# A change to a kernel

A Trainium2 kernel in raw Bass. Each change is traced through the code before it is run; then its result is given, and at the end why.

## The inputs

From the reference program:

~~~python
kernel_name = 'mk_vit_tower_d1_tok_img768_r4_f00210'
~~~

The reference program's inputs, by name, type and shape:

~~~text
x: float32 [16, 3, 64, 64]
L0_tok_W0: float32 [64, 48]
L0_tok_b0: float32 [64]
L0_tok_W1: float32 [64, 192]
L0_tok_b1: float32 [64]
L0_tok_W2: float32 [64, 768]
L0_tok_b2: float32 [64]
L0_tok_Wf: float32 [192, 192]
L0_tok_bf: float32 [192]
L0_tok_idx0: int32 [4096]
L0_tok_idx1: int32 [1024]
L0_tok_idx2: int32 [256]
L0_attn_W_attn: float32 [192, 576]
L0_attn_b_attn: float32 [576]
L0_attn_W_proj: float32 [192, 192]
L0_attn_b_proj: float32 [192]
L0_ffn_weights_in: float32 [21, 192]
L0_ffn_weights_out: float32 [21, 192]
~~~

## The kernel

This version passes the check below. Parts that the changes do not touch are left out, as marked.

~~~python
import concourse.bass as bass
from concourse import mybir
from contextlib import ExitStack
B, CH, IMG = 16, 3, 64
GP, EMB = 16, 64
D = 3 * EMB
S = IMG * IMG // GP
P = 128
TT = S // P
NT = B * TT
H, HS = 12, 16
HALF = D // 2
F0, F1, F2 = CH, 4 * CH, 16 * CH
T1, T2 = S // 4, S // 16
NODES = 21
NCO = 32
EPS = 1e-5
PARTS = 3
KQ = 6 * HS
KM = KQ + 2
G = 3
HG = H // G
SU = 9
SCALE = 0.25
class Image:
    def __init__(self, pair, off):
        self.pair, self.off = pair, off
        number = off if isinstance(pair, int) else None
        self.first, self.second, self.last = number == 0, number == 1, number == B - 1
    def __add__(self, n):
        return Image(self.pair, self.off + n)
    def __sub__(self, n):
        return Image(self.pair, self.off - n)
    def count(self, per, more=0):
        return self.pair * (2 * per) + (self.off * per + more)
def vit_tower_kernel(nc, x0, x1, x2, ix0, ix1, ix2, w0, w1t, w2t, wft, bcol, bf,
# ... lines 37 to 39 left out
    ALU = mybir.AluOpType
    ACT = mybir.ActivationFunctionType
    AX = mybir.AxisListType
    ctx = ExitStack()
    with ctx:
        def sb(name, shape, dt=fp32):
            return ctx.enter_context(nc.sbuf_tensor(name, shape, dt))
        def sem(name):
            return ctx.enter_context(nc.semaphore(name))
        ID = sb("ID", [P, P])
        CARRY = sb("CARRY", [1, 2])
        IDB = sb("IDB", [P, P], bf16)
        MASKQ = sb("MASKQ", [P, 4, P], bf16)
# ... lines 53 to 55 left out
        WFS = sb("WFS", [EMB, 3, D])
        WA = sb("WA", [HALF, 2, 3 * D])
        WP = sb("WP", [HALF, 2, D])
        WIN = sb("WIN", [HALF, 2, NODES])
        WEX = sb("WEX", [NCO, D])
        BC = sb("BC", [EMB, 3])
        BFB = sb("BFB", [P, D])
        BQK = sb("BQK", [HALF, 4])
        BV = sb("BV", [P, D])
        BP = sb("BP", [P, D])
# ... lines 66 to 68 left out
        CB = sb("CB", [P, D])
        C0 = sb("C0", [GP * F0, D])
        HT = sb("HT", [P, NT, D])
        ST = sb("ST", [P, NT, 6])
        MV = sb("MV", [P, NT, 2])
        VE = sb("VE", [P, NT])
        SD = sb("SD", [P, NT])
        RSTD = sb("RSTD", [P, NT])
        NMR = sb("NMR", [P, NT])
        XN = sb("XN", [P, TT, D])
        XNT = sb("XNT", [HALF, 2, S])
        PART = [sb(f"PART{i}", [HALF, 4, S], bf16) for i in range(PARTS)]
        RES = sb("RES", [HALF, 4, S])
        QS = [sb(f"QS{i}", [KM, H, S], bf16) for i in range(2)]
        KS = [sb(f"KS{i}", [KM, H, S], bf16) for i in range(2)]
        VA = [sb(f"VA{i}", [P, TT, H, 32]) for i in range(2)]
        MX = sb("MX", [P, TT, H])
        MP = sb("MP", [P, G, TT, 2, HG], bf16)
        MT = sb("MT", [2 * HG, G, S], bf16)
        OT = sb("OT", [P, 3, S])
        RC = sb("RC", [P, TT, H])
        ON = sb("ON", [P, TT, D])
        ONT = sb("ONT", [HALF, 2, S])
# ... lines 92 to 94 left out
        CO = sb("CO", [P, NT, NCO])
        with ExitStack() as early:
            tok = lambda name, shape, dt=fp32: early.enter_context(nc.sbuf_tensor(name, shape, dt))
# ... lines 98 to 107 left out
            LH = tok("LH", [P, NT, P])
            RH = tok("RH", [P, B, D])
        PT = sb("PT", [P, SU, 512])
        X2 = sb("X2", [P, 4, D])
        X2T = [sb(f"X2T{i}", [HALF, 2, P]) for i in range(4)]
        LG = sb("LG", [P, NT, NODES])
        GE = sb("GE", [P, NT, NODES])
        SG = sb("SG", [P, NT, NODES])
        NS = sb("NS", [P, NT, NODES])
        RE = sb("RE", [P, NT, 22])
        QQ = sb("QQ", [P, NT, 10])
        COT = [sb(f"COT{i}", [NCO, P]) for i in range(4)]
        OUTS = sb("OUTS", [P, 4, 2 * D])
        BANK = [ctx.enter_context(nc.psum_tensor(f"bank{i}", [P, 512], fp32)) for i in range(8)]
# ... lines 122 to 129 left out
        xn_ok, xt_ps, xnt_ok, qk_ps, p0_ok, r_ok, p1_ok, p2_ok = [
            sem(n) for n in ("xn_ok", "xt_ps", "xnt_ok", "qk_ps", "p0_ok", "r_ok", "p1_ok", "p2_ok")]
        stored, stacked = [sem(f"stored_{w}") for w in "qk"], sem("stacked")
        v_ps, v_ok = sem("v_ps"), sem("v_ok")
        s_ps, max_ok, mh_ok, mp_ok, mt_ps, mt_ok = [
            sem(n) for n in ("s_ps", "max_ok", "mh_ok", "mp_ok", "mt_ps", "mt_ok")]
        st_ps, exp_ok, av_ps, ot_ok, m_in, cut_ok, carried = [sem(n) for n in ("st_ps", "exp_ok", "av_ps", "ot_ok", "m_in", "cut_ok", "carried")]
        t1_ps, rc_ok, on_ok, t2_ps, ont_ok, pj_ps, h2_ok = [
            sem(n) for n in ("t1_ps", "rc_ok", "on_ok", "t2_ps", "ont_ok", "pj_ps", "h2_ok")]
# ... lines 139 to 144 left out
        N_CONST = 16
        S_BANK = [0, 1]
        T_BANK = [2, 3]
        O_BANK = [4, 5]
        MA, MB = 6, 7
# ... lines 150 to 152 left out
        def _(sp):
# ... lines 154 to 167 left out
            sp.dma_start(WP[:, :, :], wp.rearrange("(k p) n -> p k n", k=2)).then_inc(ld_const, 16)
            sp.dma_start(WIN[:, :, :], wint.rearrange("(k p) n -> p k n", k=2)).then_inc(ld_const, 16)
            sp.dma_start(WEX[:, :], wext).then_inc(ld_const, 16)
            sp.dma_start(IDB[:, :], identb).then_inc(ld_const, 16)
            sp.dma_start(MASKQ[:, :, :], maskq.rearrange("q (a k) -> q a k", a=1).broadcast_to([P, 4, P])).then_inc(ld_const, 16)
            sp.wait_ge(act_a, 18)
            for b in range(B):
                r = (b % 8) * T2
                sp.dma_start(RH[GP * F0:GP * F0 + T2, b, :], Z2[r:r + T2, b // 8, :]).then_inc(ld_z2, 16)
            def restack(b, par):
                def fixed(value):
                    return value if isinstance(value, int) else sp.snap(value)
                image, half, whole = fixed(b.count(1)), fixed(b.count(2, 1)), fixed(b.count(2, 2))
                in_dram = fixed(b.count(16 * PARTS, 16 * PARTS))
                view = parts[bass.ds(image, 1), :, :, :, :].rearrange("a n (w m) p s -> (a n) w (m p s)", w=2)
                def store(w, n):
                    sp.wait_ge((p0_ok, p1_ok, p2_ok)[n], half if w == 0 else whole)
                    sp.dma_start(parts[bass.ds(image, 1), n, 2 * w:2 * w + 2, :, :].rearrange("a m p s -> p (a m) s"),
                                 PART[n][:, 2 * w:2 * w + 2, :]).then_inc(stored[w], 16)
                def load(w, dst):
                    sp.wait_ge(stored[w], in_dram)
                    row = 0
                    for n in (3, 2, 1):
                        src = view[0:n, w, :] if w else view[3 - n:4 - n, w, :].broadcast_to([n, H * HS * S])
                        sp.dma_start(dst[row:row + n * HS, :, :].rearrange("r h s -> r (h s)"),
                                     src.rearrange("n (d c) -> n d c", d=HS)).then_inc(stacked, 16)
                        row += n * HS
                store(0, 0)
                store(0, 1)
                store(0, 2)
                store(1, 0)
                load(0, QS[par])
                store(1, 1)
                store(1, 2)
                load(1, KS[par])
            for par in range(2):
                restack(Image(0, par), par)
            with sp.Fori(0, (B - 2) // 2) as i:
                for par in range(2):
                    restack(Image(i, 2 + par), par)
            for k in range(NT // 4):
                sp.wait_ge(o_ok, 2 * k + 2)
                sp.dma_start(out[4 * k * P:(4 * k + 4) * P, :].rearrange("(t p) d -> p t d", p=P),
                             OUTS[:, 2 * (k % 2):2 * (k % 2) + 2, :].rearrange("p a (t d) -> p (a t) d", d=D)).then_inc(out_ok[k % 2], 16)
            for n in range(2):
                sp.wait_ge(out_ok[n], 16 * (NT // 8))
        @block.gpsimd
        def _(pool):
# ... lines 216 to 227 left out
            for i in range(2):
# ... lines 229 to 231 left out
                pool.wait_ge(va_init, 4 + 2 * i)
            pool.memset(CARRY[:, :], 0.0).then_inc(va_init, 1)
            pool.memset(CO[:, :, 0:1], 0.0).then_inc(va_init, 1)
            pool.wait_ge(va_init, 8)
            def low(b, w):
                pool.wait_ge(p1_ok, b.count(2, w + 1))
                pool.tensor_tensor(PART[2][:, 2 * w:2 * w + 2, :], RES[:, 2 * w:2 * w + 2, :], PART[1][:, 2 * w:2 * w + 2, :],
                                   ALU.subtract).then_inc(p2_ok, 1)
            def causal(b, g):
                for r in range(3):
                    if r != 1:
                        n = 2 * g + (r == 2)
                        if not (b.first and n == 0):
                            pool.wait_ge(carried, b.count(6, n))
                        pool.wait_ge(exp_ok, b.count(SU, 3 * g + (2 if r == 0 else 3)))
                        pool.tensor_tensor(CARRY[:, 1:2], CARRY[:, 0:1], CARRY[:, 0:1], ALU.add).then_inc(carried, 1)
                    n = 2 if r < 2 else 4
                    e = PT[:, 3 * g + r, :].rearrange("p (h q) -> p h q", h=n)[:, :, 0:P]
                    pool.affine_select(out=e, in_=e, compare_op=ALU.is_ge, fill=0.0, base=0,
                                       pattern=[[0, n], [1, P]], channel_multiplier=-1).then_inc(cut_ok, 1)
            def step(b, has_front, has_back):
                if has_front:
                    low(b + 1, 0)
                if has_back:
                    causal(b - 1, 2)
                if has_front:
                    low(b + 1, 1)
                causal(b, 0)
                causal(b, 1)
            low(Image(0, 0), 0)
            low(Image(0, 0), 1)
            step(Image(0, 0), True, False)
# ... lines 264 to 266 left out
                step(Image(i, 1), True, True)
            step(Image(0, B - 2), True, True)
            step(Image(0, B - 1), False, True)
            causal(Image(0, B - 1), 2)
        @block.scalar
        def _(act):
            act.wait_ge(ld_const, 16 * N_CONST)
            job = 0
            def a_bank():
                return BANK[job % 4]
# ... lines 277 to 301 left out
            def front(b):
                act.wait_ge(xt_ps, b.count(1, 1))
                nc.scalar.copy(XNT[:, :, :], BANK[MB][0:HALF, :].rearrange("p (k s) -> p k s", k=2)).then_inc(xnt_ok, 1)
            def first_part(b, w):
                act.wait_ge(qk_ps, b.count(2, w + 1))
                if not b.first:
                    act.wait_ge(stored[w], b.count(16 * PARTS))
                for m in range(2):
                    ins = nc.scalar.activation(PART[0][:, 2 * w + m, :], BANK[MB][0:HALF, m * S:(m + 1) * S],
                                               ACT.Identity, bias=BQK[:, 2 * w + m:2 * w + m + 1])
                ins.then_inc(p0_ok, 1)
            def middle(b, w):
                act.wait_ge(r_ok, b.count(2, w + 1))
                nc.scalar.copy(PART[1][:, 2 * w:2 * w + 2, :], RES[:, 2 * w:2 * w + 2, :]).then_inc(p1_ok, 1)
            def outputs_t(b):
                act.wait_ge(t2_ps, b.count(1, 1))
                nc.scalar.copy(ONT[:, :, :], BANK[MA][0:HALF, :].rearrange("p (k s) -> p k s", k=2)).then_inc(ont_ok, 1)
            def out_group(b, late):
                if not b.first and not late:
                    act.wait_ge(t1_ps, b.count(2))
                if late:
                    act.wait_ge(av_ps, b.count(3, 3))
                    nc.scalar.copy(OT[:, 2, :], BANK[O_BANK[1]][:, 0:S]).then_inc(ot_ok, 1)
                else:
                    act.wait_ge(av_ps, b.count(3, 2))
                    nc.scalar.copy(OT[:, 0:2, :], BANK[O_BANK[0]][:, :].rearrange("p (g s) -> p g s", g=2)).then_inc(ot_ok, 1)
            def exps(b, par, g):
                for v in range(3 * g, 3 * g + 3):
                    act.wait_ge(st_ps, b.count(SU, v + 1))
                    if not b.first and v % 3 == 0:
                        act.wait_ge(av_ps, (b - 1).count(3, g + 1))
                    nc.scalar.activation(PT[:, v, :], BANK[T_BANK[(SU * par + v) % 2]][:, :], ACT.Exp, scale=SCALE).then_inc(exp_ok, 1)
            def maxima(b, par, g):
                act.wait_ge(mt_ps, b.count(G, g + 1))
                bank = MA if g == 0 else MB
                nc.scalar.copy(MT[:, g, :], BANK[bank][0:2 * HG, 0:S // 2].bitcast(bf16)).then_inc(mt_ok, 1)
                act.wait_ge(mt_ok, b.count(G, g + 1))
                for part in range(2):
                    act.dma_start(QS[par][KQ + part:KQ + part + 1, HG * g:HG * (g + 1), :],
                                  MT[HG * part:HG * (part + 1), g, :]).then_inc(m_in, 16)
            def step(b, par, has_ahead, has_front, has_back):
                if has_front:
                    first_part(b + 1, 0)
                if has_back:
                    out_group(b - 1, False)
                if has_front:
                    middle(b + 1, 0)
                if has_back:
                    exps(b - 1, 1 - par, 2)
                if has_front:
                    first_part(b + 1, 1)
                maxima(b, par, 0)
                if has_front:
                    middle(b + 1, 1)
                if has_back:
                    out_group(b - 1, True)
                exps(b, par, 0)
                maxima(b, par, 1)
                if has_back:
                    outputs_t(b - 1)
                exps(b, par, 1)
                maxima(b, par, 2)
                if has_ahead:
                    front(b + 2)
            front(Image(0, 0))
            for w in range(2):
                first_part(Image(0, 0), w)
                middle(Image(0, 0), w)
            front(Image(0, 1))
            step(Image(0, 0), 0, True, True, False)
            step(Image(0, 1), 1, True, True, True)
            with act.Fori(1, B // 2 - 1) as i:
                step(Image(i, 0), 0, True, True, True)
                step(Image(i, 1), 1, True, True, True)
            step(Image(0, B - 2), 0, False, True, True)
            step(Image(0, B - 1), 1, False, False, True)
            last = Image(0, B - 1)
            out_group(last, False)
            exps(last, 1, 2)
            out_group(last, True)
            outputs_t(last)
            act.wait_ge(var_ok, 2)
            nc.scalar.activation(SD[:, :], VE[:, :], ACT.Sqrt).then_inc(sd_ok, 1)
            for k in range(NT):
                act.wait_ge(x2t_ps, k + 1)
                if k >= 4:
                    act.wait_ge(lg_ps, k - 3)
# ... lines 389 to 397 left out
        def _(dve):
# ... lines 399 to 447 left out
            def norm(b):
                if not b.first:
                    dve.wait_ge(xt_ps, b.count(1))
                for t in range(TT):
                    k = b.count(TT, t)
                    ins = nc.vector.tensor_scalar(XN[:, t, :], HT[:, bass.ds(k, 1), :].rearrange("p a d -> p (a d)"),
                                                  RSTD[:, bass.ds(k, 1)], NMR[:, bass.ds(k, 1)], ALU.mult, ALU.add)
                ins.then_inc(xn_ok, 1)
            def row_max(b, par, u):
                dve.wait_ge(s_ps, b.count(SU, u + 1))
                if u % 3 == 0 and not b.first:
                    dve.wait_ge(mp_ok, (b - 1).count(G, u // 3 + 1))
                bank = BANK[S_BANK[(SU * par + u) % 2]]
                g, r = u // 3, u % 3
                if r == 0:
                    nc.vector.reduce_max(MX[:, 0, HG * g:HG * (g + 1)], bank[:, :].rearrange("p (h k) -> p h k", h=4), AX.X).then_inc(max_ok, 1)
                else:
                    nc.vector.reduce_max(MX[:, 1, HG * g + 2 * r - 2:HG * g + 2 * r], bank[:, :].rearrange("p (h k) -> p h k", h=2), AX.X).then_inc(max_ok, 1)
            def rest(b, w):
                dve.wait_ge(p0_ok, b.count(2, w + 1))
                if not b.first:
                    dve.wait_ge(p2_ok, (b - 1).count(2, w + 1))
                for m in range(2):
                    ins = nc.vector.scalar_tensor_tensor(RES[:, 2 * w + m, :], BANK[MB][0:HALF, m * S:(m + 1) * S],
                                                         BQK[:, 2 * w + m:2 * w + m + 1], PART[0][:, 2 * w + m, :], ALU.add, ALU.subtract)
                ins.then_inc(r_ok, 1)
            def values(b, par):
                dve.wait_ge(v_ps, b.count(1, 1))
                if not (b.first or b.second):
                    dve.wait_ge(av_ps, (b - 1).count(3))
                for t in range(TT):
                    ins = nc.vector.tensor_tensor(VA[par][:, t, :, 0:HS], BANK[MB][:, t * D:(t + 1) * D].rearrange("p (h d) -> p h d", h=H),
                                                  BV[:, :].rearrange("p (h d) -> p h d", h=H), ALU.add)
                ins.then_inc(v_ok, 1)
            def normalise(b, t):
                dve.wait_ge(t1_ps, b.count(2, t + 1))
                o = BANK[T1_BANK[t]][:, 0:3 * P].rearrange("p (h c) -> p h c", h=H)
                nc.vector.reciprocal(RC[:, t, :], o[:, :, HS]).then_inc(rc_ok, 1)
                dve.wait_ge(rc_ok, b.count(2, t + 1))
                nc.vector.tensor_tensor(ON[:, t, :].rearrange("p (h c) -> p h c", h=H), o[:, :, 0:HS],
                                        RC[:, t, :].rearrange("p (h a) -> p h a", a=1).broadcast_to([P, H, HS]), ALU.mult).then_inc(on_ok, 1)
            def minus_max(b, g):
                dve.wait_ge(max_ok, b.count(SU, 3 * g + 3))
                if not b.first:
                    dve.wait_ge(mt_ps, (b - 1).count(G, g + 1))
                mx = MX[:, :, HG * g:HG * (g + 1)]
                nc.vector.tensor_scalar(MP[:, g, :, 0, :], mx, -1.0, None, ALU.mult).then_inc(mh_ok, 1)
                dve.wait_ge(mh_ok, b.count(G, g + 1))
                nc.vector.scalar_tensor_tensor(MP[:, g, :, 1, :], mx, -1.0, MP[:, g, :, 0, :], ALU.mult, ALU.subtract).then_inc(mp_ok, 1)
            def residual(b):
                dve.wait_ge(pj_ps, b.count(1, 1))
                hv = HT[:, bass.ds(b.count(TT), TT), :]
                nc.vector.tensor_tensor(H2[:, :, :], BANK[MA][:, 0:2 * D].rearrange("p (t d) -> p t d", t=2), hv, ALU.add).then_inc(h2_ok, 1)
                dve.wait_ge(h2_ok, b.count(2, 1))
                nc.vector.tensor_tensor(H2[:, :, :], H2[:, :, :], BP[:, :].rearrange("p (a d) -> p a d", a=1).broadcast_to([P, 2, D]),
                                        ALU.add).then_inc(h2_ok, 1)
                dve.wait_ge(h2_ok, b.count(2, 2))
                for t in range(TT):
                    nc.vector.bn_stats(ST2[:, t, :], H2[:, t, :]).then_inc(st2_ok, 1)
                dve.wait_ge(st2_ok, b.count(2, 2))
                nc.vector.tensor_scalar(hv, H2[:, :, :], 1.0, None, ALU.mult)
                for t in range(TT):
                    nc.vector.bn_aggr(MV2[:, t, :], ST2[:, t, :]).then_inc(mv2_ok, 1)
                dve.wait_ge(mv2_ok, b.count(2, 2))
                nc.vector.tensor_scalar(MV[:, bass.ds(b.count(TT), TT), :], MV2[:, :, :], 1.0, None, ALU.mult).then_inc(mvh_ok, 1)
            def step(b, par, has_ahead, has_front, has_back):
                row_max(b, par, 0)
                row_max(b, par, 1)
                if has_front:
                    rest(b + 1, 0)
                row_max(b, par, 2)
                minus_max(b, 0)
                if has_front:
                    rest(b + 1, 1)
                row_max(b, par, 3)
                row_max(b, par, 4)
                row_max(b, par, 5)
                minus_max(b, 1)
                if has_back:
                    normalise(b - 1, 0)
                    normalise(b - 1, 1)
                row_max(b, par, 6)
                row_max(b, par, 7)
                if has_front:
                    values(b + 1, 1 - par)
                row_max(b, par, 8)
                minus_max(b, 2)
                if has_ahead:
                    norm(b + 2)
                if has_back:
                    residual(b - 1)
            dve.wait_ge(nmr_ok, 1)
            norm(Image(0, 0))
            rest(Image(0, 0), 0)
            rest(Image(0, 0), 1)
            values(Image(0, 0), 0)
            norm(Image(0, 1))
            step(Image(0, 0), 0, True, True, False)
            step(Image(0, 1), 1, True, True, True)
            with dve.Fori(1, B // 2 - 1) as i:
                step(Image(i, 0), 0, True, True, True)
                step(Image(i, 1), 1, True, True, True)
            step(Image(0, B - 2), 0, False, True, True)
            step(Image(0, B - 1), 1, False, False, True)
            normalise(Image(0, B - 1), 0)
            normalise(Image(0, B - 1), 1)
            residual(Image(0, B - 1))
            dve.wait_ge(mvh_ok, B)
            rstd(2)
            dve.wait_ge(nmr_ok, 2)
            for k in range(NT):
                if k >= 4:
                    dve.wait_ge(x2t_ps, k - 3)
                nc.vector.tensor_scalar(X2[:, k % 4, :], HT[:, k, :], RSTD[:, k:k + 1], NMR[:, k:k + 1], ALU.mult, ALU.add).then_inc(x2_ok, 1)
                if k % 8 == 7 and k > 8:
                    g = k // 8 - 1
# ... lines 564 to 599 left out
        def _(pe):
# ... lines 601 to 680 left out
            def xn_t(b):
                pe.wait_ge(xn_ok, b.count(1, 1))
                if b.second:
                    pe.wait_ge(v_ok, 1)
                elif not b.first:
                    pe.wait_ge(mt_ok, (b - 2).count(G, G))
                for k in range(2):
                    for t in range(TT):
                        ins = nc.tensor.transpose(BANK[MB][0:HALF, k * S + t * P:k * S + (t + 1) * P], XN[:, t, k * HALF:(k + 1) * HALF], ID[:, :])
                ins.then_inc(xt_ps, 1)
            def qk(b, w):
                pe.wait_ge(xnt_ok, b.count(1, 1))
                if w == 1:
                    pe.wait_ge(r_ok, b.count(2, 1))
                for m in range(2):
                    for k in range(2):
                        ins = nc.tensor.matmul(BANK[MB][0:HALF, m * S:(m + 1) * S], WA[:, k, (2 * w + m) * HALF:(2 * w + m + 1) * HALF],
                                               XNT[:, k, :], start=k == 0, stop=k == 1)
                ins.then_inc(qk_ps, 1)
            def v_proj(b):
                if b.first:
                    pe.wait_ge(r_ok, 2)
                else:
                    pe.wait_ge(mt_ok, (b - 1).count(G, 2))
                for t in range(TT):
                    for k in range(2):
                        ins = nc.tensor.matmul(BANK[MB][:, t * D:(t + 1) * D], XNT[:, k, t * P:(t + 1) * P], WA[:, k, 2 * D:3 * D],
                                               start=k == 0, stop=k == 1)
                ins.then_inc(v_ps, 1)
            def scores(b, par, u):
# ... lines 711 to 718 left out
                if r == 0:
                    for j in range(HG):
                        h = HG * g + j
                        nc.tensor.matmul(bank[:, j * P:(j + 1) * P], QS[par][0:KQ, h, 0:P], KS[par][0:KQ, h, 0:P], start=j == 0, stop=False)
                    nc.tensor.matmul(bank[:, :], IDB[:, :], MASKQ[:, :, :].rearrange("p a k -> p (a k)"), start=False, stop=True).then_inc(s_ps, 1)
                else:
                    for j in range(2):
                        h = HG * g + 2 * (r - 1) + j
                        nc.tensor.matmul(bank[:, j * S:(j + 1) * S], QS[par][0:KQ, h, P:S], KS[par][0:KQ, h, :], start=j == 0, stop=False)
                    nc.tensor.matmul(bank[:, :].rearrange("p (h k) -> p h k", h=2)[:, :, P:S], IDB[:, :], MASKQ[:, 0:2, :],
                                     start=False, stop=True).then_inc(s_ps, 1)
            def max_t(b, g):
                pe.wait_ge(mp_ok, b.count(G, g + 1))
                bank = MA if g == 0 else MB
                if g == 0 and not (b.first or b.second):
                    pe.wait_ge(h2_ok, (b - 1).count(2))
                if g == 1 and not b.last:
                    pe.wait_ge(r_ok, b.count(2, 4))
                if g == 2 and not b.last:
                    pe.wait_ge(v_ok, b.count(1, 2))
                if g > 0 and b.last:
                    pe.wait_ge(mt_ok, b.count(G, 0 if g == 1 else 2))
                for t in range(TT):
                    ins = nc.tensor.transpose(BANK[bank][0:2 * HG, t * P // 2:(t + 1) * P // 2].bitcast(bf16),
                                              MP[:, g, t, :, :].rearrange("p a h -> p (a h)"), IDB[:, :])
                ins.then_inc(mt_ps, 1)
            def scores_t(b, par, v):
                if b.first:
                    if v >= 2:
                        pe.wait_ge(exp_ok, v - 1)
                else:
                    pe.wait_ge(exp_ok, b.count(SU, v - 1))
                bank = BANK[T_BANK[(SU * par + v) % 2]]
                g, r = v // 3, v % 3
                if r == 0:
                    pe.wait_ge(m_in, b.count(G * 32, 32 * (g + 1)))
                if r < 2:
                    for j in range(2):
                        h = HG * g + 2 * r + j
# ... lines 758 to 763 left out
            def weighted(b, par, g):
                pe.wait_ge(cut_ok, b.count(SU, 3 * g + 3))
                if g == 0 and not b.first:
                    pe.wait_ge(ot_ok, (b - 1).count(2, 1))
                if g == 2 and not b.first:
                    pe.wait_ge(on_ok, b.count(2))
                if g == 0:
                    pe.wait_ge(v_ok, b.count(1, 1))
                bank = BANK[O_BANK[g // 2]]
                c = (g % 2) * S
                for j in range(4):
                    nc.tensor.matmul(bank[32 * j:32 * j + 32, c:c + S], VA[par][:, 0, 4 * g + j, :],
                                     PT[:, 3 * g + j // 2, (j % 2) * S:(j % 2 + 1) * S], start=True, stop=False, skip_group_check=True)
                for j in range(4):
                    ins = nc.tensor.matmul(bank[32 * j:32 * j + 32, c + P:c + S], VA[par][:, 1, 4 * g + j, :],
                                           PT[:, 3 * g + 2, j * P:(j + 1) * P], start=False, stop=True, skip_group_check=True)
                ins.then_inc(av_ps, 1)
            def out_t(b, t):
                pe.wait_ge(ot_ok, b.count(2, 2))
                if t == 1:
                    pass
                elif b.last:
                    pe.wait_ge(h2_ok, b.count(2))
                else:
                    pe.wait_ge(mt_ok, b.count(G, G + 1))
                for g in range(3):
                    ins = nc.tensor.transpose(BANK[T1_BANK[t]][:, g * P:(g + 1) * P], OT[:, g, t * P:(t + 1) * P], ID[:, :])
                ins.then_inc(t1_ps, 1)
# ... lines 792 to 796 left out
                ins.then_inc(t2_ps, 1)
            def project(b):
                pe.wait_ge(ont_ok, b.count(1, 1))
                for t in range(TT):
                    for k in range(2):
                        ins = nc.tensor.matmul(BANK[MA][:, t * D:(t + 1) * D], ONT[:, k, t * P:(t + 1) * P], WP[:, k, :], start=k == 0, stop=k == 1)
                ins.then_inc(pj_ps, 1)
            def step(b, par, has_ahead, has_front, has_back):
                pe.wait_ge(stacked, b.count(6 * 16, 6 * 16))
                scores(b, par, 0)
                scores(b, par, 1)
                if has_front:
                    qk(b + 1, 0)
                if has_back:
                    weighted(b - 1, 1 - par, 1)
                scores(b, par, 2)
                if has_back:
                    scores_t(b - 1, 1 - par, 6)
                    scores_t(b - 1, 1 - par, 7)
                if has_front:
                    qk(b + 1, 1)
                max_t(b, 0)
                if has_back:
                    scores_t(b - 1, 1 - par, 8)
                scores(b, par, 3)
                scores(b, par, 4)
                if has_back:
                    weighted(b - 1, 1 - par, 2)
                scores(b, par, 5)
                scores_t(b, par, 0)
                scores_t(b, par, 1)
                if has_back:
                    out_t(b - 1, 0)
                    out_t(b - 1, 1)
                max_t(b, 1)
                scores(b, par, 6)
                scores_t(b, par, 2)
                scores(b, par, 7)
                if has_front:
                    v_proj(b + 1)
                if has_back:
                    on_t(b - 1)
                scores(b, par, 8)
                scores_t(b, par, 3)
                scores_t(b, par, 4)
                max_t(b, 2)
                weighted(b, par, 0)
                if has_back:
                    project(b - 1)
                scores_t(b, par, 5)
                if has_ahead:
                    xn_t(b + 2)
            xn_t(Image(0, 0))
            qk(Image(0, 0), 0)
            qk(Image(0, 0), 1)
            v_proj(Image(0, 0))
            xn_t(Image(0, 1))
            step(Image(0, 0), 0, True, True, False)
            step(Image(0, 1), 1, True, True, True)
            with pe.Fori(1, B // 2 - 1) as i:
                step(Image(i, 0), 0, True, True, True)
                step(Image(i, 1), 1, True, True, True)
            step(Image(0, B - 2), 0, False, True, True)
            step(Image(0, B - 1), 1, False, False, True)
            last = Image(0, B - 1)
            weighted(last, 1, 1)
            for v in range(6, 9):
                scores_t(last, 1, v)
            weighted(last, 1, 2)
            out_t(last, 0)
            out_t(last, 1)
# ... lines 868 to 914 left out
def kernel(x, L0_tok_W0, L0_tok_b0, L0_tok_W1, L0_tok_b1, L0_tok_W2, L0_tok_b2, L0_tok_Wf, L0_tok_bf,
# ... lines 916 to 925 left out
    def by_width(a):
        return a.reshape(a.shape[:-1] + (2, H, HS)).swapaxes(-1, -2).reshape(a.shape)
# ... lines 928 to 952 left out
    args = [nc.dram_tensor(n, a.shape, mybir.dt.from_np(a.dtype), kind="ExternalInput").ap() for n, a in arrays.items()]
    out = nc.dram_tensor("out", (B * S, D), mybir.dt.float32, kind="ExternalOutput").ap()
    parts = nc.dram_tensor("parts", (B, PARTS, 4, HALF, S), mybir.dt.bfloat16, kind="Internal").ap()
# ... lines 956 to 959 left out
~~~

## The check

Each version is built for the chip and then run in the instruction-level simulator with its race detector on. The run must end, and the outputs must be finite and agree with the reference within bounds. A version can fail by a data race, a semaphore race, a deadlock, NaN or inf, wrong values, a read of memory that it has not written, or a refusal by the build. The simulator fills memory that was never written with NaN and refuses most reads of bytes that still belong to an earlier tile.

## Change 1, to the kernel above

~~~diff
--- before.py
+++ after.py
@@ -26,7 +26,7 @@
     def __init__(self, pair, off):
         self.pair, self.off = pair, off
         number = off if isinstance(pair, int) else None
-        self.first, self.second, self.last = number == 0, number == 1, number == B - 1
+        self.first, self.second, self.late, self.last = number == 0, number == 1, number == B - 2, number == B - 1
     def __add__(self, n):
         return Image(self.pair, self.off + n)
     def __sub__(self, n):
@@ -174,37 +174,52 @@
             for b in range(B):
                 r = (b % 8) * T2
                 sp.dma_start(RH[GP * F0:GP * F0 + T2, b, :], Z2[r:r + T2, b // 8, :]).then_inc(ld_z2, 16)
-            def restack(b, par):
+            def step(b, par, has_front, has_own=True):
                 def fixed(value):
                     return value if isinstance(value, int) else sp.snap(value)
-                image, half, whole = fixed(b.count(1)), fixed(b.count(2, 1)), fixed(b.count(2, 2))
-                in_dram = fixed(b.count(16 * PARTS, 16 * PARTS))
-                view = parts[bass.ds(image, 1), :, :, :, :].rearrange("a n (w m) p s -> (a n) w (m p s)", w=2)
+                f = b + 1
+                image, half, whole = fixed(f.count(1)), fixed(f.count(2, 1)), fixed(f.count(2, 2))
+                in_dram = fixed(f.count(16 * PARTS, 16 * PARTS))
+                in_rows = [fixed(b.count(G, g + 1)) for g in range(G)] if has_own else None
+                view = parts[bass.ds(image, 1), :, :, :, :].rearrange("a n (w m) p s -> (a n) w (m p s)", w=2) if has_front else None
                 def store(w, n):
-                    sp.wait_ge((p0_ok, p1_ok, p2_ok)[n], half if w == 0 else whole)
-                    sp.dma_start(parts[bass.ds(image, 1), n, 2 * w:2 * w + 2, :, :].rearrange("a m p s -> p (a m) s"),
-                                 PART[n][:, 2 * w:2 * w + 2, :]).then_inc(stored[w], 16)
+                    if has_front:
+                        sp.wait_ge((p0_ok, p1_ok, p2_ok)[n], half if w == 0 else whole)
+                        sp.dma_start(parts[bass.ds(image, 1), n, 2 * w:2 * w + 2, :, :].rearrange("a m p s -> p (a m) s"),
+                                     PART[n][:, 2 * w:2 * w + 2, :]).then_inc(stored[w], 16)
                 def load(w, dst):
-                    sp.wait_ge(stored[w], in_dram)
-                    row = 0
-                    for n in (3, 2, 1):
-                        src = view[0:n, w, :] if w else view[3 - n:4 - n, w, :].broadcast_to([n, H * HS * S])
-                        sp.dma_start(dst[row:row + n * HS, :, :].rearrange("r h s -> r (h s)"),
-                                     src.rearrange("n (d c) -> n d c", d=HS)).then_inc(stacked, 16)
-                        row += n * HS
+                    if has_front:
+                        sp.wait_ge(stored[w], in_dram)
+                        row = 0
+                        for n in (3, 2, 1):
+                            src = view[0:n, w, :] if w else view[3 - n:4 - n, w, :].broadcast_to([n, H * HS * S])
+                            sp.dma_start(dst[row:row + n * HS, :, :].rearrange("r h s -> r (h s)"),
+                                         src.rearrange("n (d c) -> n d c", d=HS)).then_inc(stacked, 16)
+                            row += n * HS
+                def maxima(g):
+                    if has_own:
+                        sp.wait_ge(mt_ok, in_rows[g])
+                        sp.dma_start(QS[par][KQ:KM, HG * g:HG * (g + 1), :],
+                                     MT[:, g, :]).then_inc(m_in, 16)
                 store(0, 0)
                 store(0, 1)
+                maxima(0)
                 store(0, 2)
                 store(1, 0)
-                load(0, QS[par])
                 store(1, 1)
+                load(0, QS[1 - par])
                 store(1, 2)
-                load(1, KS[par])
-            for par in range(2):
-                restack(Image(0, par), par)
-            with sp.Fori(0, (B - 2) // 2) as i:
-                for par in range(2):
-                    restack(Image(i, 2 + par), par)
+                maxima(1)
+                load(1, KS[1 - par])
+                maxima(2)
+            step(Image(0, -1), 1, True, False)
+            step(Image(0, 0), 0, True)
+            step(Image(0, 1), 1, True)
+            with sp.Fori(1, B // 2 - 1) as i:
+                step(Image(i, 0), 0, True)
+                step(Image(i, 1), 1, True)
+            step(Image(0, B - 2), 0, True)
+            step(Image(0, B - 1), 1, False)
             for k in range(NT // 4):
                 sp.wait_ge(o_ok, 2 * k + 2)
                 sp.dma_start(out[4 * k * P:(4 * k + 4) * P, :].rearrange("(t p) d -> p t d", p=P),
@@ -237,27 +252,29 @@
                 pool.wait_ge(p1_ok, b.count(2, w + 1))
                 pool.tensor_tensor(PART[2][:, 2 * w:2 * w + 2, :], RES[:, 2 * w:2 * w + 2, :], PART[1][:, 2 * w:2 * w + 2, :],
                                    ALU.subtract).then_inc(p2_ok, 1)
-            def causal(b, g):
-                for r in range(3):
-                    if r != 1:
-                        n = 2 * g + (r == 2)
-                        if not (b.first and n == 0):
-                            pool.wait_ge(carried, b.count(6, n))
-                        pool.wait_ge(exp_ok, b.count(SU, 3 * g + (2 if r == 0 else 3)))
-                        pool.tensor_tensor(CARRY[:, 1:2], CARRY[:, 0:1], CARRY[:, 0:1], ALU.add).then_inc(carried, 1)
+            def causal(b, g, own):
+                n = 2 * g + own
+                if not (b.first and n == 0):
+                    pool.wait_ge(carried, b.count(6, n))
+                pool.wait_ge(exp_ok, b.count(SU, 3 * g + 2 + own))
+                pool.tensor_tensor(CARRY[:, 1:2], CARRY[:, 0:1], CARRY[:, 0:1], ALU.add).then_inc(carried, 1)
+                for r in ([0, 1], [2])[own]:
                     n = 2 if r < 2 else 4
                     e = PT[:, 3 * g + r, :].rearrange("p (h q) -> p h q", h=n)[:, :, 0:P]
                     pool.affine_select(out=e, in_=e, compare_op=ALU.is_ge, fill=0.0, base=0,
                                        pattern=[[0, n], [1, P]], channel_multiplier=-1).then_inc(cut_ok, 1)
             def step(b, has_front, has_back):
+                if has_back:
+                    causal(b - 1, 2, 0)
                 if has_front:
                     low(b + 1, 0)
                 if has_back:
-                    causal(b - 1, 2)
+                    causal(b - 1, 2, 1)
                 if has_front:
                     low(b + 1, 1)
-                causal(b, 0)
-                causal(b, 1)
+                for g in range(2):
+                    causal(b, g, 0)
+                    causal(b, g, 1)
             low(Image(0, 0), 0)
             low(Image(0, 0), 1)
             step(Image(0, 0), True, False)
@@ -267,7 +284,8 @@
                 step(Image(i, 1), True, True)
             step(Image(0, B - 2), True, True)
             step(Image(0, B - 1), False, True)
-            causal(Image(0, B - 1), 2)
+            causal(Image(0, B - 1), 2, 0)
+            causal(Image(0, B - 1), 2, 1)
         @block.scalar
         def _(act):
             act.wait_ge(ld_const, 16 * N_CONST)
@@ -325,59 +343,61 @@
                 else:
                     act.wait_ge(av_ps, b.count(3, 2))
                     nc.scalar.copy(OT[:, 0:2, :], BANK[O_BANK[0]][:, :].rearrange("p (g s) -> p g s", g=2)).then_inc(ot_ok, 1)
-            def exps(b, par, g):
-                for v in range(3 * g, 3 * g + 3):
-                    act.wait_ge(st_ps, b.count(SU, v + 1))
-                    if not b.first and v % 3 == 0:
-                        act.wait_ge(av_ps, (b - 1).count(3, g + 1))
-                    nc.scalar.activation(PT[:, v, :], BANK[T_BANK[(SU * par + v) % 2]][:, :], ACT.Exp, scale=SCALE).then_inc(exp_ok, 1)
-            def maxima(b, par, g):
+            def exp(b, par, v):
+                act.wait_ge(st_ps, b.count(SU, v + 1))
+                if not b.first and v % 3 == 0:
+                    act.wait_ge(av_ps, (b - 1).count(3, v // 3 + 1))
+                nc.scalar.activation(PT[:, v, :], BANK[T_BANK[(SU * par + v) % 2]][:, :], ACT.Exp, scale=SCALE).then_inc(exp_ok, 1)
+            def maxima(b, g):
                 act.wait_ge(mt_ps, b.count(G, g + 1))
                 bank = MA if g == 0 else MB
                 nc.scalar.copy(MT[:, g, :], BANK[bank][0:2 * HG, 0:S // 2].bitcast(bf16)).then_inc(mt_ok, 1)
-                act.wait_ge(mt_ok, b.count(G, g + 1))
-                for part in range(2):
-                    act.dma_start(QS[par][KQ + part:KQ + part + 1, HG * g:HG * (g + 1), :],
-                                  MT[HG * part:HG * (part + 1), g, :]).then_inc(m_in, 16)
-            def step(b, par, has_ahead, has_front, has_back):
+            def step(b, par, has_ahead, has_front, has_back, has_old):
                 if has_front:
                     first_part(b + 1, 0)
                 if has_back:
+                    exp(b - 1, 1 - par, 6)
+                    exp(b - 1, 1 - par, 7)
                     out_group(b - 1, False)
                 if has_front:
                     middle(b + 1, 0)
                 if has_back:
-                    exps(b - 1, 1 - par, 2)
+                    exp(b - 1, 1 - par, 8)
                 if has_front:
                     first_part(b + 1, 1)
-                maxima(b, par, 0)
+                maxima(b, 0)
                 if has_front:
                     middle(b + 1, 1)
                 if has_back:
                     out_group(b - 1, True)
-                exps(b, par, 0)
-                maxima(b, par, 1)
+                exp(b, par, 0)
+                exp(b, par, 1)
+                maxima(b, 1)
+                exp(b, par, 2)
                 if has_back:
                     outputs_t(b - 1)
-                exps(b, par, 1)
-                maxima(b, par, 2)
+                exp(b, par, 3)
+                exp(b, par, 4)
                 if has_ahead:
                     front(b + 2)
+                maxima(b, 2)
+                exp(b, par, 5)
             front(Image(0, 0))
             for w in range(2):
                 first_part(Image(0, 0), w)
                 middle(Image(0, 0), w)
             front(Image(0, 1))
-            step(Image(0, 0), 0, True, True, False)
-            step(Image(0, 1), 1, True, True, True)
+            step(Image(0, 0), 0, True, True, False, False)
+            step(Image(0, 1), 1, True, True, True, False)
             with act.Fori(1, B // 2 - 1) as i:
-                step(Image(i, 0), 0, True, True, True)
-                step(Image(i, 1), 1, True, True, True)
-            step(Image(0, B - 2), 0, False, True, True)
-            step(Image(0, B - 1), 1, False, False, True)
+                step(Image(i, 0), 0, True, True, True, True)
+                step(Image(i, 1), 1, True, True, True, True)
+            step(Image(0, B - 2), 0, False, True, True, True)
+            step(Image(0, B - 1), 1, False, False, True, True)
             last = Image(0, B - 1)
+            for v in range(6, 9):
+                exp(last, 1, v)
             out_group(last, False)
-            exps(last, 1, 2)
             out_group(last, True)
             outputs_t(last)
             act.wait_ge(var_ok, 2)
@@ -498,6 +518,8 @@
                 dve.wait_ge(pj_ps, b.count(1, 1))
                 hv = HT[:, bass.ds(b.count(TT), TT), :]
                 nc.vector.tensor_tensor(H2[:, :, :], BANK[MA][:, 0:2 * D].rearrange("p (t d) -> p t d", t=2), hv, ALU.add).then_inc(h2_ok, 1)
+            def residual_bias(b):
+                hv = HT[:, bass.ds(b.count(TT), TT), :]
                 dve.wait_ge(h2_ok, b.count(2, 1))
                 nc.vector.tensor_tensor(H2[:, :, :], H2[:, :, :], BP[:, :].rearrange("p (a d) -> p a d", a=1).broadcast_to([P, 2, D]),
                                         ALU.add).then_inc(h2_ok, 1)
@@ -510,48 +532,53 @@
                     nc.vector.bn_aggr(MV2[:, t, :], ST2[:, t, :]).then_inc(mv2_ok, 1)
                 dve.wait_ge(mv2_ok, b.count(2, 2))
                 nc.vector.tensor_scalar(MV[:, bass.ds(b.count(TT), TT), :], MV2[:, :, :], 1.0, None, ALU.mult).then_inc(mvh_ok, 1)
-            def step(b, par, has_ahead, has_front, has_back):
+            def step(b, par, has_ahead, has_front, has_back, has_old):
                 row_max(b, par, 0)
                 row_max(b, par, 1)
                 if has_front:
                     rest(b + 1, 0)
                 row_max(b, par, 2)
                 minus_max(b, 0)
+                row_max(b, par, 3)
                 if has_front:
                     rest(b + 1, 1)
-                row_max(b, par, 3)
                 row_max(b, par, 4)
+                if has_old:
+                    residual(b - 2)
                 row_max(b, par, 5)
                 minus_max(b, 1)
                 if has_back:
                     normalise(b - 1, 0)
                     normalise(b - 1, 1)
                 row_max(b, par, 6)
+                if has_ahead:
+                    norm(b + 2)
                 row_max(b, par, 7)
                 if has_front:
                     values(b + 1, 1 - par)
                 row_max(b, par, 8)
                 minus_max(b, 2)
-                if has_ahead:
-                    norm(b + 2)
-                if has_back:
-                    residual(b - 1)
+                if has_old:
+                    residual_bias(b - 2)
             dve.wait_ge(nmr_ok, 1)
             norm(Image(0, 0))
             rest(Image(0, 0), 0)
             rest(Image(0, 0), 1)
             values(Image(0, 0), 0)
             norm(Image(0, 1))
-            step(Image(0, 0), 0, True, True, False)
-            step(Image(0, 1), 1, True, True, True)
+            step(Image(0, 0), 0, True, True, False, False)
+            step(Image(0, 1), 1, True, True, True, False)
             with dve.Fori(1, B // 2 - 1) as i:
-                step(Image(i, 0), 0, True, True, True)
-                step(Image(i, 1), 1, True, True, True)
-            step(Image(0, B - 2), 0, False, True, True)
-            step(Image(0, B - 1), 1, False, False, True)
+                step(Image(i, 0), 0, True, True, True, True)
+                step(Image(i, 1), 1, True, True, True, True)
+            step(Image(0, B - 2), 0, False, True, True, True)
+            step(Image(0, B - 1), 1, False, False, True, True)
+            residual(Image(0, B - 2))
+            residual_bias(Image(0, B - 2))
             normalise(Image(0, B - 1), 0)
             normalise(Image(0, B - 1), 1)
             residual(Image(0, B - 1))
+            residual_bias(Image(0, B - 1))
             dve.wait_ge(mvh_ok, B)
             rstd(2)
             dve.wait_ge(nmr_ok, 2)
@@ -683,7 +710,7 @@
                 if b.second:
                     pe.wait_ge(v_ok, 1)
                 elif not b.first:
-                    pe.wait_ge(mt_ok, (b - 2).count(G, G))
+                    pe.wait_ge(v_ok, (b - 1).count(1, 1))
                 for k in range(2):
                     for t in range(TT):
                         ins = nc.tensor.transpose(BANK[MB][0:HALF, k * S + t * P:k * S + (t + 1) * P], XN[:, t, k * HALF:(k + 1) * HALF], ID[:, :])
@@ -727,15 +754,18 @@
                         nc.tensor.matmul(bank[:, j * S:(j + 1) * S], QS[par][0:KQ, h, P:S], KS[par][0:KQ, h, :], start=j == 0, stop=False)
                     nc.tensor.matmul(bank[:, :].rearrange("p (h k) -> p h k", h=2)[:, :, P:S], IDB[:, :], MASKQ[:, 0:2, :],
                                      start=False, stop=True).then_inc(s_ps, 1)
-            def max_t(b, g):
+            def max_t(b, g, has_ahead=False):
                 pe.wait_ge(mp_ok, b.count(G, g + 1))
                 bank = MA if g == 0 else MB
                 if g == 0 and not (b.first or b.second):
-                    pe.wait_ge(h2_ok, (b - 1).count(2))
+                    pe.wait_ge(ont_ok, (b - 1).count(1))
                 if g == 1 and not b.last:
                     pe.wait_ge(r_ok, b.count(2, 4))
                 if g == 2 and not b.last:
-                    pe.wait_ge(v_ok, b.count(1, 2))
+                    if has_ahead:
+                        pe.wait_ge(xnt_ok, b.count(1, 3))
+                    else:
+                        pe.wait_ge(v_ok, b.count(1, 2))
                 if g > 0 and b.last:
                     pe.wait_ge(mt_ok, b.count(G, 0 if g == 1 else 2))
                 for t in range(TT):
@@ -751,7 +781,7 @@
                 bank = BANK[T_BANK[(SU * par + v) % 2]]
                 g, r = v // 3, v % 3
                 if r == 0:
-                    pe.wait_ge(m_in, b.count(G * 32, 32 * (g + 1)))
+                    pe.wait_ge(m_in, b.count(G * 16, 16 * (g + 1)))
                 if r < 2:
                     for j in range(2):
                         h = HG * g + 2 * r + j
@@ -782,10 +812,10 @@
                 pe.wait_ge(ot_ok, b.count(2, 2))
                 if t == 1:
                     pass
-                elif b.last:
-                    pe.wait_ge(h2_ok, b.count(2))
+                elif b.first:
+                    pe.wait_ge(mt_ok, b.count(G, G + 1))
                 else:
-                    pe.wait_ge(mt_ok, b.count(G, G + 1))
+                    pe.wait_ge(h2_ok, (b - 1).count(2, 1))
                 for g in range(3):
                     ins = nc.tensor.transpose(BANK[T1_BANK[t]][:, g * P:(g + 1) * P], OT[:, g, t * P:(t + 1) * P], ID[:, :])
                 ins.then_inc(t1_ps, 1)
@@ -797,40 +827,43 @@
                 ins.then_inc(t2_ps, 1)
             def project(b):
                 pe.wait_ge(ont_ok, b.count(1, 1))
+                if not b.last and not b.late:
+                    pe.wait_ge(mt_ok, b.count(G, 2 * G + 1))
                 for t in range(TT):
                     for k in range(2):
                         ins = nc.tensor.matmul(BANK[MA][:, t * D:(t + 1) * D], ONT[:, k, t * P:(t + 1) * P], WP[:, k, :], start=k == 0, stop=k == 1)
                 ins.then_inc(pj_ps, 1)
-            def step(b, par, has_ahead, has_front, has_back):
+            def step(b, par, has_ahead, has_front, has_back, has_old):
                 pe.wait_ge(stacked, b.count(6 * 16, 6 * 16))
                 scores(b, par, 0)
                 scores(b, par, 1)
                 if has_front:
                     qk(b + 1, 0)
                 if has_back:
+                    scores_t(b - 1, 1 - par, 6)
+                    scores_t(b - 1, 1 - par, 7)
                     weighted(b - 1, 1 - par, 1)
                 scores(b, par, 2)
                 if has_back:
-                    scores_t(b - 1, 1 - par, 6)
-                    scores_t(b - 1, 1 - par, 7)
+                    scores_t(b - 1, 1 - par, 8)
                 if has_front:
                     qk(b + 1, 1)
                 max_t(b, 0)
-                if has_back:
-                    scores_t(b - 1, 1 - par, 8)
                 scores(b, par, 3)
                 scores(b, par, 4)
+                if has_old:
+                    project(b - 2)
                 if has_back:
                     weighted(b - 1, 1 - par, 2)
                 scores(b, par, 5)
                 scores_t(b, par, 0)
                 scores_t(b, par, 1)
+                scores(b, par, 6)
                 if has_back:
                     out_t(b - 1, 0)
                     out_t(b - 1, 1)
+                scores_t(b, par, 2)
                 max_t(b, 1)
-                scores(b, par, 6)
-                scores_t(b, par, 2)
                 scores(b, par, 7)
                 if has_front:
                     v_proj(b + 1)
@@ -839,29 +872,29 @@
                 scores(b, par, 8)
                 scores_t(b, par, 3)
                 scores_t(b, par, 4)
-                max_t(b, 2)
-                weighted(b, par, 0)
-                if has_back:
-                    project(b - 1)
-                scores_t(b, par, 5)
                 if has_ahead:
                     xn_t(b + 2)
+                weighted(b, par, 0)
+                scores_t(b, par, 5)
+                max_t(b, 2, has_ahead)
             xn_t(Image(0, 0))
             qk(Image(0, 0), 0)
             qk(Image(0, 0), 1)
             v_proj(Image(0, 0))
             xn_t(Image(0, 1))
-            step(Image(0, 0), 0, True, True, False)
-            step(Image(0, 1), 1, True, True, True)
+            step(Image(0, 0), 0, True, True, False, False)
+            step(Image(0, 1), 1, True, True, True, False)
             with pe.Fori(1, B // 2 - 1) as i:
-                step(Image(i, 0), 0, True, True, True)
-                step(Image(i, 1), 1, True, True, True)
-            step(Image(0, B - 2), 0, False, True, True)
-            step(Image(0, B - 1), 1, False, False, True)
+                step(Image(i, 0), 0, True, True, True, True)
+                step(Image(i, 1), 1, True, True, True, True)
+            step(Image(0, B - 2), 0, False, True, True, True)
+            step(Image(0, B - 1), 1, False, False, True, True)
             last = Image(0, B - 1)
+            scores_t(last, 1, 6)
+            scores_t(last, 1, 7)
             weighted(last, 1, 1)
-            for v in range(6, 9):
-                scores_t(last, 1, v)
+            scores_t(last, 1, 8)
+            project(Image(0, B - 2))
             weighted(last, 1, 2)
             out_t(last, 0)
             out_t(last, 1)
~~~

### Trace

1. The diff, hunk by hunk.
- `Image` gains `late` (number 14).
- SP: `restack` becomes `step(b, ...)`, which restacks image b+1 into `QS[1 - par]` and `KS[1 - par]`. The MT→QS DMAs move here from ACT, now one per g, adding 16 to `m_in`.
- GpSimd: `causal` is split by `own`, and its first part for g=2 moves ahead of `low`.
- ACT: `exps` becomes `exp` per v. `maxima` loses its DMAs and its `mt_ok` wait. `front(b + 2)` now precedes `maxima(b, 2)`.
- DVE: `residual` is split and delayed to b-2; `norm` and `rest` move.
- PE waits: `xn_t` takes `v_ok`, `max_t` takes `ont_ok`/`xnt_ok`, `scores_t` counts 16 per g, `out_t` takes `h2_ok`, and `project` gains `mt_ok`.
- PE order: `project(b - 2)`, `xn_t` before `max_t(b, 2)`, `scores(b, par, 6)` earlier, and `scores_t` 6 and 7 before `weighted` 1.

2. SP restacking. `step(Image(0,-1), 1, True, False)` fills QS[0] for image 0, and step 0 fills QS[1] for image 1. The middle step b fills the slot that b-1 used. Could `scores_t(b-1, 8)` still read it? The load follows `store(1, 1)`, which waits `p1_ok` at 2(b+1)+2. ACT's `middle(b + 1, 1)` comes after `exp(b - 1, 1 - par, 8)`, which waited `st_ps`. Step 15 has `has_front` False, so its only work is the three maxima DMAs. Closed.

3. The merged DMA. The source is `MT[:, g, :]`, 8 partitions; the destination is QS rows 96 and 97 with four heads each: 8×256 elements on both sides, the same row-major order as the two old halves. Can increments of two g's mix in `m_in`? The Trainium skill's DMA page warns that DMAs in flight on one semaphore can fill each other's count. `maxima(b, 1)` on ACT follows `exp(b, par, 0)`, whose scores passed the wait for g=0. `maxima(b, 2)` follows exp 3, and the next image's g=0 follows exp 6. Each DMA is thus issued only after the previous count was seen: 48b+16, 48b+32, 48b+48.

4. MT overwrite. The copy for (b+1, g) waits `mt_ps` of `max_t(b+1, g)`. PE reaches that after `scores_t(b, 3g)`, which waited `m_in`. For g=2, `scores_t(b, 6)` runs in step b+1 before its last line. No conflict.

5. GpSimd. n=2g+own keeps `carried` at 6b+n. The waits are exp counts 3g+2 and 3g+3, and the cuts total nine per image. Does moving `causal(b - 1, 2, 0)` ahead of `low(b + 1, 0)` make a cycle? It needs exp 6 and 7, which ACT issues before `middle(b + 1, 0)`; `scores_t` 6 and 7 precede `weighted(b-1, 1)`, so `out_group` is also fed. No cycle.

6. Bank MA in step b: `max_t(b,0)`, `project(b-2)`, probably `out_t(b-1,0)` and `on_t(b-1)` (the `T1_BANK` line and `on_t` are left out), then `max_t(b+1,0)`. `project(b-2)` waits `mt_ok` at 3(b-2)+7 = 3b+1, the copy of (b,0): 7 at b=2, 46 at b=15. `out_t(b-1,0)` waits `h2_ok` at 2(b-2)+1, the first add that reads the projection. `max_t(b,0)` waits `ont_ok` at b-1, so `outputs_t(b-2)` has read. In the epilogue `project(14)` needs `ont_ok` 15, and `out_t(15)` needs `h2_ok` 29, given by `residual(14)`. ONT is rewritten only after `on_t(b-1)`, behind `project(b-2)` on PE. The order is sound.

7. DVE order. `residual(b - 2)` sits between row_max 4 and 5, and PE's `project(b - 2)` between scores 4 and 5. It waits on `maxima(b, 0)`, which needs `qk(b+1, 1)`, issued earlier on PE. `norm(b + 2)` waits `xt_ps` at b+2, meaning `xn_t(b+1)` from the step before. There is no cycle here.

8. Bank MB in step b: `qk(b+1,0)`, `qk(b+1,1)`, `max_t(b,1)`, `v_proj(b+1)`, `xn_t(b+2)`, `max_t(b,2)`, and in the next step `qk(b+2,0)`. `max_t(b,1)` waits `r_ok` 2b+4, `v_proj` waits `mt_ok` 3b+2, `xn_t(b+2)` waits `v_ok` b+2, and `max_t(b,2)` waits `xnt_ok` b+3. Four of the handovers are covered.

9. The fifth handover: what makes `qk(b+2,0)` wait for ACT's copy of `max_t(b,2)` out of MB? `qk` prints `pe.wait_ge(xnt_ok, b.count(1, 1))`, for image b+2 the value b+3. That increment comes from `front(b + 2)`, which now stands before `maxima(b, 2)` on ACT, so it does not cover the copy. The old `xn_t` wait on `mt_ok`, `(b - 2).count(G, G)`, was the ordering, and it was removed.

10. Other routes to that order, with b=0 and PE starting step 1. PE waits `stacked` at 192. Image 1's last load is `load(1, KS[1 - par])` in SP step 0, placed before `maxima(2)`, so it needs `mt_ok` 2 only. Next come `scores(1,·,0)` and `scores(1,·,1)`. Their opening lines are left out; their printed work writes the S banks from QS rows 0 to 95, with nothing about MT or MB. `qk(2, 0)` follows at once. The first printed wait on image 0's third copy is `scores_t(0, 6)`, through `m_in` at 48, and it stands after `qk(b + 1, 0)`.

11. The accesses. ACT reads `BANK[MB][0:8, 0:128]` in `maxima(0, 2)`. PE writes `BANK[MB][0:96, 0:512]` in `qk(2, 0)` with `start=True`. The ranges overlap in bank and quadrant, and no printed wait orders them. The PSUM page of the Trainium skill says two engines on one bank and quadrant at once raise a collision. The same gap recurs at every step through 13; after step 14 there is no `qk`.

12. Weighing. Counts, slots, MA and the DMA semaphores close. The MB handover is open on every schedule as an ordering, even where the copy would usually finish while two score groups run. A happens-before detector should report it during step 1. No deadlock or semaphore fault was found ahead of it. The forecast is a data race on bank 7 between `maxima(b, 2)` and `qk(b + 2, 0)`; the remaining doubt lies in the left-out head of `scores`.

Verdict before the run: it fails with a data race (chance of passing: 10 in 100).

### Result

The version failed with a data race.

~~~text
PsumBankConflict: PSUM bank conflict (core 0): Activation READ(bank7) and the earlier PE WRITE(bank7) both use PSUM bank 7, partitions 0-31, and nothing orders them: the earlier instruction is PE instruction #263 and engine Activation is only synchronized with PE instructions through #251.
Prior Instruction I-2644 :  PE Matmult out=[dt.float32@bank7_set+256:[[512, 96], [1, 256]]] in=[dt.float32@XNT_set+256:[[512, 96], [1, 256]], dt.float32@WA_set+672:[[1152, 96], [1, 96]]] start_tensor_calc=False stop_tensor_calc=True tile_size=(128, 128) tile_position=(0, 0)  update:S[qk_ps]++1
Current Instruction I-853 : ACT TensorCopy wait:S[mt_ps]>=3 out=[dt.bfloat16@MT_set+512:[[768, 8], [1, 256]]] in=[dt.bfloat16@bank7_set:[[1024, 8], [1, 256]]]  update:S[mt_ok]++1
~~~

## Trying a fix

Step 9 found it. PE #263 (I-2644, offset 256, WA 672: w=0, m=1, k=1) is the last matmul of `qk(2, 0)`; ACT's I-853, `mt_ps>=3`, is `maxima(0, 2)`. `qk` must itself wait for that copy, since `xn_t` now precedes `max_t(b, 2)`.

~~~diff
--- before.py
+++ after.py
@@ -717,4 +717,6 @@
                 ins.then_inc(xt_ps, 1)
             def qk(b, w):
+                if w == 0 and not (b.first or b.second):
+                    pe.wait_ge(mt_ok, (b - 2).count(G, G))
                 pe.wait_ge(xnt_ok, b.count(1, 1))
                 if w == 1:
~~~

For image b the wait is 3(b-2)+3 on `mt_ok`: 3 for image 2, 42 for image 15, each time the third copy of b-2. Its `max_t` precedes `qk` on PE, and ACT reaches the copy without this `qk`, so no cycle arises. The next `mt_ok` increment needs a later `max_t(b - 1, 0)`, so the count is safe. The other MA and MB handovers recount cleanly; the doubt left is a fault in lines not printed. Chance of passing: 88 in 100.

The patched version passed the check.

The run confirms that the added wait closes the reported pair and that no further fault shows in the simulator; the patched version was not run on a chip. It cures the fault and keeps the new order of the change; `qk(b + 2, 0)` and what stands behind it on PE no longer overlap the copy. "`qk` must itself wait" is too strong: the same wait on PE anywhere between `max_t(b, 2)` and `qk(b + 2, 0)`, such as at the head of `step`, would do.

## Why change 1 failed

Two engines on one PSUM bank and quadrant need an ordering between them; the rule comes from the message and the PSUM page of the Trainium skill. Before the change two things gave it: the `mt_ok` wait in `xn_t`, and `front(b + 2)` standing after `maxima(b, 2)`. A chip could be harmed, by a collision if the accesses coincide, or by overwritten maxima if PE runs first; not run.

The trace in hindsight. Steps 9 to 11 decided it and reached the real cause. Step 9's "was the ordering" is too narrow for the old `xn_t` wait: the old place of `front(b + 2)` behind `maxima(b, 2)` ordered the pair as well, through `xnt_ok`. Step 12 does not fit this run in "the copy would usually finish while two score groups run": the message puts the PE write earlier than the ACT read. Step 9's "fifth" handover is the sixth in step 8's own list; the one not counted, `qk(b+1,0)` to `qk(b+1,1)`, is covered by `r_ok` 2b+3. Step 10 rested on the left-out head of `scores`; the result settles that no wait there ordered the pair. Step 6 leaned on the left-out `on_t` and `T1_BANK`; the patched version, which keeps those lines, raised no objection.

To carry over. When a pipeline reorder moves one user of a shared PSUM bank behind another, recheck every handover around the cycle, including the last reader against the first writer of the next step. Check also whether a removed wait ordered a later instruction on that queue.
